# A change to a kernel

A Trainium2 kernel in Tile. Each change is traced through the code before it is run; then its result is given, and at the end why.

## The reference

~~~python
import numpy as np
import jax
import jax.numpy as jnp
def _softmax(x, axis=-1):
    return jax.nn.softmax(x, axis=axis)
def _gelu(x):
    return jax.nn.gelu(x, approximate=True)
def _silu(x):
    return jax.nn.silu(x)
def _sigmoid(x):
    return jax.nn.sigmoid(x)
def _layernorm(x, axis=-1, eps=1e-05):
    m = jnp.mean(x, axis=axis, keepdims=True)
    v = jnp.var(x, axis=axis, keepdims=True)
    return (x - m) / jnp.sqrt(v + eps)
def _scatter_add(tgt, idx, src, axis=0):
    return tgt.at[idx].add(src)
def _segment_sum(src, seg, n):
    return jax.ops.segment_sum(src, seg, n)
kernel_name = 'mk_gnn_preln_d1_gnn_r8_1a4c0d'
def setup_inputs(seed: int=0):
    np.random.seed(seed)
    _w = jnp.asarray
    def _rec_inputs():
        import jax
        import jax.numpy as jnp
        _gk = jax.random.key(seed)
        x = -0.0005121 + 1.001 * jax.random.normal(jax.random.fold_in(_gk, 1), (6250, 64), jnp.float32)
        _s = jax.random.randint(jax.random.fold_in(_gk, 2), (100000,), 0, 6250, jnp.int32)
        _d = jax.random.randint(jax.random.fold_in(_gk, 3), (100000,), 0, 6250, jnp.int32)
        _loop = jnp.arange(6250, dtype=jnp.int32)
        src = jnp.concatenate([_s, _d, _loop])
        dst = jnp.concatenate([_d, _s, _loop])
        _o = jnp.argsort(dst, stable=True)
        src = src[_o]
        dst = dst[_o]
        edge_attr_64 = -8.16379e-05 + 0.999858 * jax.random.normal(jax.random.fold_in(_gk, 12), (206250, 64), jnp.float32)
        return (x, src, dst, edge_attr_64)
    x, src, dst, edge_attr_64 = _rec_inputs()
    def _L0_gnn_setup():
        import jax, jax.numpy as jnp
        import numpy as np
        N_NODES = 6250
        N_EDGES = 200000
        HID = 64
        key = jax.random.key(seed)
        ks = jax.random.split(key, 8)
        node_feat = jax.random.normal(ks[0], (N_NODES, HID), dtype=jnp.float32)
        edge_feat = jax.random.normal(ks[1], (N_EDGES, HID), dtype=jnp.float32)
        src = jax.random.randint(ks[2], (N_EDGES,), 0, N_NODES, dtype=jnp.int32)
        dst = jax.random.randint(ks[3], (N_EDGES,), 0, N_NODES, dtype=jnp.int32)
        s1 = 1.0 / np.sqrt(HID)
        s2 = 1.0 / np.sqrt(2 * HID)
        W1 = jax.random.uniform(ks[4], (HID, 2 * HID), jnp.float32, -s1, s1)
        b1 = jax.random.uniform(ks[5], (2 * HID,), jnp.float32, -s1, s1)
        W2 = jax.random.uniform(ks[6], (2 * HID, HID), jnp.float32, -s2, s2)
        b2 = jax.random.uniform(ks[7], (HID,), jnp.float32, -s2, s2)
        return {'node_feat': node_feat, 'edge_feat': edge_feat, 'src': src, 'dst': dst, 'W1': W1, 'b1': b1, 'W2': W2, 'b2': b2}
    _L0_gnn_all = _L0_gnn_setup()
    _L0_gnn_in = {k: v for k, v in _L0_gnn_all.items() if k in ('W1', 'b1', 'W2', 'b2')}
    del _L0_gnn_all
    return {'x': x, 'src': src, 'dst': dst, 'edge_attr_64': edge_attr_64, 'L0_gnn_W1': _L0_gnn_in['W1'], 'L0_gnn_b1': _L0_gnn_in['b1'], 'L0_gnn_W2': _L0_gnn_in['W2'], 'L0_gnn_b2': _L0_gnn_in['b2']}
def reference(x, src, dst, edge_attr_64, L0_gnn_W1, L0_gnn_b1, L0_gnn_W2, L0_gnn_b2):
    import jax
    import jax.numpy as jnp
    def _L0_gnn_ref(node_feat, edge_feat, src, dst, W1, b1, W2, b2):
        import jax, jax.numpy as jnp
        import numpy as np
        N_NODES = 6250
        N_EDGES = 200000
        HID = 64
        msg = node_feat[src] + edge_feat
        agg = jax.ops.segment_sum(msg, dst, num_segments=node_feat.shape[0])
        h = jax.nn.relu(agg @ W1 + b1)
        return h @ W2 + b2
    h = jnp.maximum(_layernorm(x, axis=-1), 0.0)
    x = x + _L0_gnn_ref(h, edge_attr_64, src, dst, L0_gnn_W1, L0_gnn_b1, L0_gnn_W2, L0_gnn_b2)
    return x
_drawn_inputs = setup_inputs
def setup_inputs(seed=0):
    import zlib
    import numpy as np
    out = dict(_drawn_inputs(seed))
    spreads = {}
    factors = {'L0_gnn_b1': 7.07, 'L0_gnn_b2': 3.761}
    for name, (base, spread) in spreads.items():
        noise = np.random.default_rng([zlib.crc32(name.encode()), seed]).standard_normal(out[name].shape)
        drawn = base * np.exp(spread * noise) if base else spread * noise
        out[name] = jnp.asarray(drawn.astype(out[name].dtype))
    for name, factor in factors.items():
        out[name] = (out[name] * factor).astype(out[name].dtype)
    return out
~~~

## The kernel

This version passes the check below. Parts that the changes do not touch are left out, as marked.

~~~python
import struct
from contextlib import ExitStack
import concourse.bass as bass
import concourse.tile as tile
from concourse import mybir
from concourse.bass import ds
from concourse.masks import make_identity
from concourse._compat import with_exitstack
F32 = mybir.dt.float32
BF16 = mybir.dt.bfloat16
I32 = mybir.dt.int32
I16 = mybir.dt.int16
# ... lines 13 to 16 left out
OP = mybir.AluOpType
AX = mybir.AxisListType
PSUM = bass.MemoryType.PSUM
P = 128
N = 6250
E = 206250
D = 64
# ... lines 24 to 26 left out
J = 8
G = -(-E // (P * J))
GN = 256
GB = 2
W = 42
CN = 42
JQ = 4
JP = 3
CT = JQ * JP
# ... lines 36 to 38 left out
WQ = 18
QP = 32
assert WQ <= QP and JQ * QP == 128 and QS[-1] + WQ == CN
# ... lines 42 to 48 stand in the diff
assert (E - (G - 1) * P * J) <= P * JL and J % JL == 0
HI = 49
LO_BITS = 7
DST_BITS = 13
V = 3
SLOTS = 127
# ... lines 55 to 61 stand in the diff
FRESH = 8
SC = ST * V
TURNS = (13, 8, 3)
# ... lines 65 to 67 left out
SECOND = (10, 11, 12, 13, 14, 15, 16)
PART = (0, 0, 12, 12, 24, 24, 36, 36, HI)
CHUNKS = ((9, 9), (11, 11), (13, 13))
# ... lines 71 to 85 stand in the diff
NWIN = TILES - NX
NS = NWIN * V
IC = -(-NWIN // P)
# ... lines 89 to 91 left out
CV = CN // V
assert NC * CN == NS and BN % CN == 0 and CV * V == CN and NX == CV
RC = P // JQ
NT = -(-NC // RC)
L1 = 256
NR = GN * P * J // L1 // P
Q1 = 64
QA = Q1 + P
assert Q1 % 32 == 0 and Q1 + 96 <= GA < QA
# ... lines 101 to 104 left out
WE = 4
MARK = 0x4300
DIGIT_BITS = 0x4200
# ... lines 108 to 121 stand in the diff
OPENING_US = 8.0
def four_bytes(byte):
    return struct.unpack("<f", bytes([byte] * 4))[0]
@with_exitstack
def gnn_kernel(ctx: ExitStack, tc: tile.TileContext, x, src_t, dst_t, dst_g, edge, w1, b1, w2, b2, out):
    nc = tc.nc
    start = [b * BN - (NX * V if b > SB else 0) for b in range(NW)] + [NS]
    while start[-1] < N:
        start.append(min(start[-1] + BN, N))
# ... lines 131 to 135 left out
    def columns_of_block(b):
        return BN if b < NW - 1 else BTL * V
    def block_of(n):
        b = min(n // STEPS, NW - 1)
        return b, n - b * STEPS
    consts = ctx.enter_context(tc.tile_pool(name="consts", bufs=1))
    dram = ctx.enter_context(tc.tile_pool(name="dram", bufs=1, space=bass.MemoryType.DRAM))
    ps = ctx.enter_context(tc.tile_pool(name="ps", bufs=2, space=PSUM))
    work = ctx.enter_context(tc.tile_pool(name="work", bufs=2))
    small = ctx.enter_context(tc.tile_pool(name="small", bufs=1))
    table = dram.tile([HI * P, D], F32, name="table")
    packed = dram.tile([QA * P * J, 1], I32, name="packed")
    packed_1 = dram.tile([(Q1 + 1) * P * J, 1], I32, name="packed_1")
    agg = consts.tile([P, ACOLS], F32, name="sums")
    h2 = consts.tile([P, HI, 2 * D], F32R, name="h2")
    kq = consts.tile([P, 2, R, 2, 2], BF16, name="kq")
    kv = consts.tile([P, R, 2, 2], BF16, name="kv")
    hotb = consts.tile([P, HOTS, HT, (WS + WL) * A8], I32, name="hotb")
    late = ctx.enter_context(tc.tile_pool(name="late", bufs=1))
    pools = [tc.tile_pool(name=n, bufs=1, reuse_waits="tile") for n in ("lists", "other")]
# ... lines 156 to 169 stand in the diff
    nc.gpsimd.memset(xl[:, HI - 1, :], 0.0)
    thirds = [(0, 16), (16, 32), (32, HI)]
    def load_x(k, queue):
        h0, h1 = thirds[k]
        h1 = min(h1, HI - 1)
        queue.dma_start(xl[:, h0:h1, :], x[h0 * P:h1 * P, :].rearrange("(h l) d -> l h d", l=P))
# ... lines 176 to 180 left out
    starts = small.tile([1, NT * RC], F32, name="starts")
    nc.vector.memset(starts, 0.0)
    ones = consts.tile([P, P], F32, name="ones")
# ... lines 184 to 190 stand in the diff
    srcl = pr.tile([P, 2, P, J], I32, name="srcl")
    for part, z in ((srcl[Q1:Q1 + 32, 0], zero[Q1:Q1 + 32]), (srcl[96:, 1], zero[96:])):
        nc.scalar.activation(part.rearrange("q p j -> q (p j)"), z.to_broadcast([32, P * J]), AF.Copy,
                             bias=float(FAR << DST_BITS))
    HW = V * P
    iota_hw = small.tile([P, IC + 1], F32, name="iota_hw")
    nc.gpsimd.iota(iota_hw, pattern=[[HW, IC + 1]], base=0, channel_multiplier=0,
                   allow_small_or_imprecise_dtypes=True)
    iota_v = pr.tile([P, P], F32, name="iota_v")
    nc.gpsimd.iota(iota_v, pattern=[[V, P]], base=-HW, channel_multiplier=0,
                   allow_small_or_imprecise_dtypes=True)
    nfirst = small.tile([P, IC], F32, name="nfirst")
    nc.gpsimd.iota(nfirst, pattern=[[HW, IC]], base=0, channel_multiplier=V,
# ... lines 204 to 208 left out
    iota = consts.tile([P, WR], F32, name="iota")
    nc.gpsimd.iota(iota, pattern=[[1, WR]], base=0, channel_multiplier=0,
# ... lines 211 to 218 left out
    for k, of in enumerate((1.0 - W, 0.5, WQ - 0.5)):
        nc.gpsimd.memset(edge_w[:, k:k + 1], of)
    needed = small.tile([1, GP], F32, name="needed")
    nc.gpsimd.iota(needed, pattern=[[31, GP]], base=NEED_P, channel_multiplier=0,
                   allow_small_or_imprecise_dtypes=True)
    begins_i = pr.tile([P, NC], I32, name="begins_i")
# ... lines 225 to 231 stand in the diff
    iota_q = small.tile([P, CQ], I16, name="iota_q")
    nc.gpsimd.iota(iota_q, pattern=[[CN, CQ]], base=CN - 1, channel_multiplier=0)
    select = consts.tile([P, W], F32, name="select")
    nc.gpsimd.memset(select, 1.0)
    for q in range(JQ):
# ... lines 237 to 241 left out
    below = small.tile([P, P], BF16, name="below")
    nc.gpsimd.affine_select(below, onesb, pattern=[[1, P]], compare_op=OP.is_gt, fill=0.0,
                            base=0, channel_multiplier=-1)
# ... lines 245 to 258 stand in the diff
    less = pr.tile([P, NR, P], BF16, tag="less", name="less")
    nc.vector.tensor_tensor(less, rest.unsqueeze(2).to_broadcast([P, NR, P]),
                            iota_v.unsqueeze(1).to_broadcast([P, NR, P]), op=OP.is_lt)
    pf = ps.tile([P, IC], F32, tag="po", name="pf", bufs=1)
    for c in range(NR):
        nc.tensor.matmul(pf, minus, from_hw[:, c, :IC], start=(c == 0), stop=False)
# ... lines 265 to 273 stand in the diff
    nhalf = small.tile([P, IC], F32, name="nhalf")
    nc.vector.tensor_scalar(nhalf, nfirst, -1.0, 0.5, op0=OP.mult, op1=OP.add)
    inside = small.tile([P, PC + 1], F32, name="inside")
# ... lines 277 to 289 left out
    first_i = small.tile([P, IC], I32, name="first_i")
    rows_of = {}
    def fetch_row(i):
        at = rows_at + i * L1 if i < 11 else squares_at + (i - 11) * L1
        rows_of[i] = agg[:, at:at + L1].bitcast(I32)
        gather(rows_of[i], dst_g.rearrange("q h (r k) -> (q h r) k", k=L1), row_i[:, i:i + 1])
    def seek(i0, n):
        for i in range(i0, i0 + n):
            nc.scalar.activation(agg[:, junk_at:junk_at + L1 // 2].bitcast(BF16), rows_of[i], AF.Sign,
                                 bias=nhalf[:, i:i + 1], accum_out=first[:, i, 1:2])
    def place(i0, n):
        to = first[:, i0:i0 + n, 0]
        nc.vector.scalar_tensor_tensor(to, first[:, i0:i0 + n, 1], -0.5, middle[:, i0:i0 + n],
                                       op0=OP.mult, op1=OP.add)
        nc.vector.tensor_tensor(first_i[:, i0:i0 + n], to, limit[:, i0:i0 + n], op=OP.min)
    rel = consts.tile([P, NT * RC, JQ, JP], BF16, name="rel")
    dst_p = consts.tile([P, GP, J], I32, name="dst_p")
    rel_p = dst_p.bitcast(F32)
    base_i = consts.tile([1, GP], I32, name="base_i")
    row2 = small.tile([P, GP], F32, name="row2")
    starts_i = small.tile([1, NC], I32, name="starts_i")
    cols = small.tile([P, NT + 1], F32, name="cols")
    cols_i = small.tile([P, NT], I32, name="cols_i")
# ... lines 313 to 320 left out
    def chunk_rows(c0, c1):
        px = known.pop(("s", c0))
        s = starts[:, c0:c1]
        nc.vector.tensor_scalar(s, px[:1, :c1 - c0], float(G * P * J - CE), None, op0=OP.min)
        nc.vector.tensor_copy(starts_i[:, c0:c1], s)
    def chunk_quarters(t0, t1):
        n = (t1 - t0) * RC
        assert n <= JP * RC
        quarters = late.tile([P, JP * RC, JQ], F32, tag="dstq", bufs=2, name="quarters")[0:1, :n]
        nc.vector.tensor_tensor(quarters, starts[:, t0 * RC:t1 * RC].unsqueeze(2).to_broadcast([1, n, JQ]),
                                row_e.unsqueeze(1).to_broadcast([1, n, JQ]), op=OP.add)
        known["q", t0] = quarters
    def chunk_columns(t0, t1, tag="po", bufs=1):
        px = ps.tile([P, NT + 1], F32, tag=tag, name="pcols", bufs=bufs)
        quarters = known.pop(("q", t0))
        rows = [(t, quarters[:, (t - t0) * RC:(t - t0 + 1) * RC, :]) for t in range(t0, t1)]
        if t0 == 0:
            rows.append((NT, row_n))
        for t, of in rows:
# ... lines 340 to 388 left out
    def load(u):
        for k in range(GB):
            load_chunk(u, k)
    hot_of = {}
    by_node = {}
# ... lines 394 to 402 left out
        at = (i * GB + c) * D
# ... lines 404 to 412 left out
        by_node[b] = spare["by_node"]
        nc.vector.tensor_copy(by_node[b][:, :n], bank[:, :n])
    def ring_runs(b, a, z):
        if b % 2 == 0:
            return [(a, z, a)]
        own = FRESH * SC
# ... lines 419 to 432 left out
    def tiles_of(g):
        return J if g < G - 1 else JL
    to_add = []
    done_at = [0] * G
    def add_sums():
        for g, pa in to_add:
            done_at[g] = max(made)
            to = agg[:, ds(bases.pop(g), W)]
# ... lines 441 to 448 left out
    def sum_group(g, tiles):
        b = g % GB
        pa = bank[:, 512 - GB * W:].rearrange("p (b w) -> p b w", b=GB)[:, b, :]
        hot = hot_g.pop(g)
# ... lines 453 to 470 left out
    def norm_mean(k):
        h0, h1 = thirds[k]
        nc.vector.tensor_reduce(mean[:, h0:h1], xh[:, h0:h1], AX.X, OP.add)
    def norm_center(k):
        h0, h1 = thirds[k]
        nc.vector.scalar_tensor_tensor(xh[:, h0:h1], wide(mean, h0, h1), -1.0 / D, xh[:, h0:h1], op0=OP.mult, op1=OP.add)
        part = agg[:, squares_at + h0 * D:squares_at + h1 * D].rearrange("p (h d) -> p h d", d=D)
        nc.scalar.activation(part, xh[:, h0:h1], AF.Square)
        squares[k] = part
    def norm_var(k):
        h0, h1 = thirds[k]
        nc.vector.tensor_reduce(var[:, h0:h1], squares.pop(k), AX.X, OP.add)
    def norm_root():
        nc.vector.tensor_scalar(var, var, 1.0 / D, EPS, op0=OP.mult, op1=OP.add)
        nc.scalar.activation(t, var, AF.Sqrt)
    def norm_scale():
# ... lines 487 to 489 left out
        nc.vector.tensor_scalar(t, t, -0.5, 1.5, op0=OP.mult, op1=OP.add)
        nc.vector.tensor_tensor(rs, rs, t, op=OP.mult)
    def norm_h(k):
        h0, h1 = thirds[k]
        nc.vector.scalar_tensor_tensor(xh[:, h0:h1], xh[:, h0:h1], 0.0, wide(rs, h0, h1), op0=OP.max, op1=OP.mult)
        nc.sync.dma_start(table.rearrange("(l h) d -> l h d", l=P)[:, h0:h1, :], xh[:, h0:h1])
    uppers = {}
    def split_upper(k):
        h0, h1 = thirds[k]
        at = squares_at + 4 * L1 + h0 * D
        upper = agg[:, at:at + (h1 - h0) * D].rearrange("p (h d) -> p h d", d=D)
        nc.vector.tensor_scalar(upper.bitcast(I32), xh[:, h0:h1].bitcast(I32), -4096, None, op0=OP.bitwise_and)
        nc.scalar.activation(h2[:, h0:h1, :D], upper, AF.Copy)
        uppers[k] = upper
    def split_lower(k):
        h0, h1 = thirds[k]
        nc.vector.tensor_tensor(h2[:, h0:h1, D:], xh[:, h0:h1], uppers.pop(k), op=OP.subtract)
    def clear(k, n):
        c = start[SB + 1]
        a, z = c + (ACOLS - c) * k // n, c + (ACOLS - c) * (k + 1) // n
        nc.scalar.activation(agg[:, a:z], zero.to_broadcast([P, z - a]), AF.Copy)
# ... lines 511 to 515 left out
    parts = [(0, Q1), (Q1, GA)]
    srcf = src.bitcast(F32)
    pts = {}
    def src_turn(k):
        a, z = parts[k]
        nc.scalar.activation(srcf[:, a * J:z * J], src[:, a * J:z * J], AF.Copy)
# ... lines 522 to 524 left out
    def src_copy(k):
        a, z = parts[k]
        nc.scalar.activation(srcl[:z - a, k], pts[k][:z - a].rearrange("q j p -> q p j"), AF.Copy)
# ... lines 528 to 537 left out
    nc.sync.dma_start(src[:, Q1 * J:], src_t[:, Q1 * J:GA * J])
    nc.sync.dma_start(dstn[:, 1], dst_rows[Q1:QA])
    norm_mean(1)
# ... lines 541 to 547 stand in the diff
    seek(0, 2)
    norm_var(0)
    place(0, 2)
    norm_center(2)
    norm_var(1)
    seek(2, 2)
# ... lines 554 to 556 left out
    seek(4, 3)
    nc.scalar.activation(row2, pe, AF.Copy)
    w1s = consts.tile([P, HID], F32, name="w1s")
    nc.sync.dma_start(w1s[:D, :], w1)
    nc.sync.dma_start(w1s[D:, :], w1)
    w2s = consts.tile([HID, D], F32, name="w2s")
# ... lines 563 to 565 left out
    b2s = consts.tile([NP, D], F32, name="b2s")
    nc.sync.dma_start(b2s, b2.partition_broadcast(NP))
    src_p = consts.tile([P, GP * J], I32, name="src_p")
    nc.sync.dma_start(src_p, src_t[:, GA * J:])
    nc.sync.dma_start(dst_p, dst_t.rearrange("p (g j) -> p g j", j=J)[:, GA:, :])
    for e in range(J // JL):
        part, of = slice(e * P * JL // J, (e + 1) * P * JL // J), slice((G - 1) * J + e * JL, (G - 1) * J + (e + 1) * JL)
        nc.sync.dma_start(src_p[part, (GP - 1) * J:(GP - 1) * J + JL], src_t[:P * JL // J, of])
        nc.sync.dma_start(dst_p[part, GP - 1, :JL], dst_t[:P * JL // J, of])
    src_copy(1)
    def table_rows(index, tmp):
        nc.vector.tensor_scalar(tmp, index, LO_BITS, None, op0=OP.logical_shift_right)
        nc.vector.tensor_scalar(index, index, P - 1, None, op0=OP.bitwise_and)
        nc.vector.scalar_tensor_tensor(index, index, float(HI), tmp, op0=OP.mult, op1=OP.add)
    def find_groups():
        nc.vector.tensor_scalar(base_i, row2[0:1, :], 0.0, float(N - 1), op0=OP.max, op1=OP.min)
        nc.vector.tensor_tensor(rel_p, dst_p, row2.unsqueeze(2).to_broadcast([P, GP, J]), op=OP.subtract)
    words_of = {}
    def fetch_words(i0, n, p, index):
        words_of[i0] = late.tile([P, 2, P], I32, name="words", bufs=2)
# ... lines 586 to 591 left out
    def unpack(i0, n, p, base, checked):
        words = words_of.pop(i0)[:p, :n]
        code = late.tile([P, 3, 2, 2, P], I16, name="code")
        both = code[:p, 0, :, :n]
# ... lines 596 to 602 stand in the diff
            nc.vector.tensor_scalar(both[:, 1], low, LO_BITS, (1 << DST_BITS - LO_BITS) - 1,
                                    op0=OP.logical_shift_right, op1=OP.bitwise_and)
            nc.vector.tensor_scalar(node, words, DST_BITS, None, op0=OP.logical_shift_right)
        def offsets():
            for i in range(n):
                nc.vector.tensor_scalar(near[:, i], node[:, i], base[:, i:i + 1], float(V),
                                        op0=OP.subtract, op1=OP.min)
            nc.vector.tensor_scalar(near, near, -1.0, 1.0, op0=OP.max, op1=OP.add)
        def inside_of():
            nc.vector.tensor_scalar(near, near, V, None, op0=OP.bitwise_and)
            nc.vector.tensor_scalar(other[:checked, :, :SLOTS], near[:checked, :, :SLOTS], 0.0, 0.0, op0=OP.is_gt,
                                    op1=OP.add, accum_out=inside[:checked, at_k:at_k + 1])
# ... lines 615 to 632 left out
    def turn_values(i, p):
        code = unpacked.pop(i)
# ... lines 635 to 638 left out
    def in_ring(cols):
        for a, z, col in cols:
            while a < z:
# ... lines 642 to 644 left out
    def key_copies(i, q, cols):
        pk = turned["k", i] if q == 0 else turned.pop(("k", i))
        for a, n, at in in_ring(cols):
            nc.scalar.activation(
                kq[:, q, at:at + n].rearrange("s i k o -> s (i k) o"),
                pk[:, q, a:a + n].rearrange("s i k -> s (i k)").unsqueeze(2).to_broadcast([P, 2 * n, 2]),
                AF.Copy)
    def value_powers(i, cols):
        pw = turned.pop(("v", i))
        for a, n, at in in_ring(cols):
            nc.scalar.activation(
                kv[:, at:at + n].rearrange("s i k o -> s (i k) o"),
                pw[:, a:a + n].rearrange("s i k -> s (i k)").unsqueeze(2).to_broadcast([P, 2 * n, 2]),
                AF.Copy)
# ... lines 659 to 664 left out
    def unpack_pair(i0):
        n = min(2, IC - i0)
        return unpack(i0, n, P, nfirst[:, i0:i0 + n], min(P, NWIN - i0 * P) if n == 1 else P)
# ... lines 668 to 696 left out
    def second_picks():
        flag, ends, prk = flags["flag"], flags["ends"], flags.pop("rank")
        fl = small.tile([P, 4, IC], F32, name="fl")
        rank, one = fl[:, 0, :], fl[:, 1, :]
        of = fl[:, 2:4, :].rearrange("p a i -> p i a")
        nc.vector.tensor_scalar(of[:, :, 0], nfirst, float(V), None, op0=OP.add)
        nc.vector.tensor_scalar(of[:, :, 1], ends[:, :IC], float(SLOTS), float(EA), op0=OP.add, op1=OP.min)
        nc.vector.tensor_scalar(one, nfirst, float(DUMP), None, op0=OP.subtract)
        nc.vector.scalar_tensor_tensor(rank, prk, 1.0, flag, op0=OP.add, op1=OP.mult)
        pick = late.tile([P, IC, NX], F32, tag="part", name="pick")
        nc.vector.tensor_tensor(pick, rank.unsqueeze(2).to_broadcast([P, IC, NX]),
                                iota[:, 1:NX + 1].unsqueeze(1).to_broadcast([P, IC, NX]), op=OP.is_equal)
        flags["pick"], flags["of"], flags["one"] = pick, of, one
    def second_words():
        pick, of, one = flags["pick"], flags["of"], flags["one"]
        pxn = ps.tile([P, 2 + NX], F32, tag="po", name="pxn", bufs=1)
        px, pn = pxn[:, :2], pxn[:, 2:]
        for i in range(IC):
            nc.tensor.matmul(px[:NX, :], pick[:, i, :], of[:, i, :], start=(i == 0), stop=(i == IC - 1))
# ... lines 716 to 718 left out
    def second_found():
        px, pn = flags.pop("found")
        second_i = small.tile([NX, 1], I32, name="second_i")
        nc.vector.tensor_copy(second_i, px[:NX, 1:2])
        nc.vector.tensor_scalar(second_b, px[:NX, 0:1], float(V), None, op0=OP.subtract)
        nc.vector.tensor_scalar(second_n, pn[:1, :], float(DUMP), float(DUMP), op0=OP.add, op1=OP.min)
        flags["i"] = second_i
    def second_fetch():
        queue.insert(0, (WORDS_US / 2, lambda: fetch_words(2 * PC, 1, NX, [flags.pop("i")[:, :]])))
# ... lines 728 to 731 left out
    def outside(k):
        over = ps.tile([P, 512], F32, tag="po", name="over", bufs=1)[:, :GP * J]
# ... lines 734 to 742 left out
    def limits():
        nc.vector.tensor_reduce(sums_of[:, 0:1], bad[:, :2], AX.X, OP.add)
        nc.vector.tensor_reduce(sums_of[:, 1:2], inside, AX.X, OP.add)
        nc.vector.tensor_reduce(sums_of[:, 2:3], bad[:, 2:], AX.X, OP.add)
# ... lines 747 to 751 left out
    odd_i = small.tile([1, 1], I32, name="odd_i")
    def limits_found():
        pb = known.pop("b")
        nc.vector.tensor_scalar(found[:, 0:1], pb[:1, 0:1], 0.0, None, op0=OP.is_gt)
        nc.vector.tensor_scalar(found[:, 1:2], pb[:1, 1:2], float(EA), None, op0=OP.not_equal)
        nc.vector.tensor_scalar(found[:, 2:3], pb[:1, 2:3], 2.0 * EA, None, op0=OP.not_equal)
# ... lines 758 to 764 stand in the diff
    def encode(k):
        c, n = k * EB % R, min(EB, TILES - k * EB)
        at = work.tile([P, EB, 2, A8], BF16, name="at", bufs=1)
        of = work.tile([P, EB, 2, WE], BF16, name="of", bufs=1)
        for to, iota_k, m, key in ((at, iota_a, A8, kq[:, 0]), (of, iota_w, WE, kq[:, 1])):
            nc.vector.tensor_tensor(
                to[:, :n].rearrange("s i k (m o) -> s (i k) m o", o=2),
# ... lines 772 to 774 left out
        pairs_of = of[:, :n].rearrange("s i k (m o) -> s (i k) m o", o=2)
        nc.vector.tensor_tensor(pairs_of, pairs_of, kv[:, c:c + n].rearrange("s i k o -> s (i k) o").unsqueeze(2)
                                .to_broadcast([P, 2 * n, WE // 2, 2]), op=OP.mult)
        codes[k] = at, of
    def rows_of_tiles(j):
        if j * HT >= TILES:
            return
        at, of = codes[j * HT // EB]
        o, n = j * HT % EB, min(HT, TILES - j * HT)
        hot = hotb[:, j % HOTS]
        for k, c, m in ((0, 0, WS), (1, WS * A8, WL)):
            nc.vector.tensor_tensor(
                hot[:SLOTS, :n, c:c + m * A8].rearrange("s i (w a) -> s i w a", a=A8),
                at[:SLOTS, o:o + n, k].unsqueeze(2).to_broadcast([SLOTS, n, m, A8]),
                of[:SLOTS, o:o + n, k, :m].unsqueeze(3).to_broadcast([SLOTS, n, m, A8]), op=OP.mult)
        hots[j] = hot.bitcast(F8)
    def count(n):
        t0 = (n - 1) * ST
        m = min(PAIR, TILES - t0)
        pc = ps.tile([P, 1024], F32, tag="pc", name="pc")
        for j in range(m):
            hot = hots[(t0 + j) // HT][:, (t0 + j) % HT]
            nc.tensor.matmul(pc[:, j * WPC:j * WPC + HI], hot[:, :P], hot[:, P:P + HI], start=True, stop=True)
        b, s = block_of(n - 1)
        own = HI - (BY_VECTOR if n == NSTEP - 1 else 0)
        of = pc.bitcast(U8).rearrange("p (m h k) -> p h m k", h=WPC, k=4)
# ... lines 801 to 807 stand in the diff
        if a == 0:
            pvs[b] = ps.tile([P, 512], F32, tag="pv", name="pv")[:, :columns_of_block(b)]
        c = ring_from(b)
        for h in range(a, z):
            nc.tensor.matmul(pvs[b], h2[:, h, :], ring[:, h, c:c + columns_of_block(b)], start=(h == 0), stop=(h == HI - 1))
    after = consts.tile([P, HI * D], F32, tag="x", name="after")
    XB = 4
    spare = {}
    at = [0]
    def cut(n):
        at[0] += n
        assert at[0] <= HI * D
        return after[:, at[0] - n:at[0]]
    kept = [(b, min(b + XB, NW), b // XB % 2) for b in range(0, NW, XB)] + [(NW, NB, 2)]
    xs = [cut(n * 2 * D)[:NP].rearrange("p (b k d) -> p b k d", b=n, k=2) for n in (XB, XB, NB - NW)]
# ... lines 823 to 825 left out
    spare["by_node"] = cut(BN // CN * D)
    tail = cut(NX * V)
    hids.append(spare["by_node"][:, :BN])
    hots_p = [cut(J * W) for _ in range(GB)]
    hids.append(hots_p[0][:, :BN])
    spare["hotp"] = [a.rearrange("p (j w) -> p j w", j=J) for a in hots_p]
    SECONDS = [(SB + 1) * STEPS + FRESH + 1 + 4 * k for k in range(-(-NX // 2))]
    def add_products(b):
        pv = pvs.pop(b)
        n = nodes(b)
        for a, z, c in at_columns(b, 0, n):
            to = agg[:, start[b] + a:start[b] + z]
            if b <= SB:
                nc.vector.tensor_copy(to, pv[:, c:c + z - a])
            else:
                nc.vector.tensor_tensor(to, to, pv[:, c:c + z - a], op=OP.add)
        if b == SB:
            for a, z, c in at_columns(b, n, n + NX * V):
                nc.vector.tensor_copy(tail[:, a - n:z - n], pv[:, c:c + z - a])
    def add_seconds(k):
        n = min(2, NX - k)
        node = nc.values_load_multi_w_load_instructions(
            second_n[0:1, k:k + n], engines=[mybir.EngineType.DVE], min_val=0, max_val=DUMP,
            skip_runtime_bounds_check_because="sums of a node's number and 0, at most DUMP by a min")[1]
        for j in range(n):
            to = agg[:, ds(node[j], V)]
            nc.vector.tensor_tensor(to, to, tail[:, (k + j) * V:(k + j + 1) * V], op=OP.add)
    def residual(g):
# ... lines 854 to 856 left out
        while b < b1:
            z = b + 1
            while z < b1 and pairs[z] == pairs[b]:
                z += 1
            to = xs[slot][:, b - b0:z - b0]
            if pairs[b] < NP:
                nc.vector.memset(to[pairs[b] // 64 * 64:], 0.0)
            nc.sync.dma_start(to[:pairs[b]], x[start[b]:start[z], :].rearrange("(b p k) d -> p b k d", p=pairs[b], k=2))
            b = z
    def add_b2(g):
# ... lines 867 to 869 left out
        to = xs[slot][:, :b1 - b0].rearrange("p b k d -> p (b k) d")
        nc.vector.tensor_tensor(to, to, b2s.unsqueeze(1).to_broadcast([NP, n, D]), op=OP.add)
# ... lines 872 to 874 left out
    def mlp_hidden(b, k=0):
        n = start[b + 1] - start[b]
        made[b >= NW] = start[b + 1]
# ... lines 878 to 881 left out
    def mlp_product(b, k=0):
        hid = outs[b]
        po = ps.tile([P, 2, D], F32, tag="pc" if k else "po", name="po", bufs=2 if k else 1)
# ... lines 885 to 887 left out
    def mlp_add(b):
        assert b in biased
        y = xs_of[b][:pairs[b]]
        nc.vector.tensor_tensor(y, outs.pop(b)[:pairs[b]], y, op=OP.add)
    def mlp_store(b):
# ... lines 893 to 898 stand in the diff
        rows = edge[g * P * J:g * P * J + P * n, :].rearrange("(p e j) d -> e p (j d)", e=J // n, j=n)
        for e in range(J // n):
            nc.sync.dma_start(parts_of[g][e * P * n // J:(e + 1) * P * n // J, :n].rearrange("p j d -> p (j d)"),
                              rows[e])
# ... lines 903 to 913 stand in the diff
        while queue and pool[0] <= us:
# ... lines 915 to 925 stand in the diff
    for i in range(7, IC):
        fetch_row(i)
    norm_scale()
    for f in unpack_pair(0):
        f()
    turn(0, P, columns(0))
    place(2, 5)
# ... lines 933 to 937 left out
    chunk_starts(0, 2 * RC, "pc", 2)
    encode(0)
    rows_of_tiles(0)
    chunk_rows(0, 2 * RC)
    chunk_quarters(0, 2)
    chunk_columns(0, 2, "pc", 2)
    seek(7, 4)
    pools[0].__exit__(None, None, None)
    ring = ctx.enter_context(pools[1]).tile([P, HI, (STEPS + FRESH) * SC], F32R, name="ring")
    def first_loads():
# ... lines 948 to 962 stand in the diff
        87: [lambda: chunk_starts(2 * RC, NC)],
        89: [lambda: chunk_rows(2 * RC, NC)],
        90: [lambda: chunk_quarters(2, NT)],
# ... lines 966 to 973 stand in the diff
    for n in range(2 * RP):
        before.setdefault(106 + 14 * n, []).append(lambda n=n: inside_rel(n))
    for k in range(3):
        before.setdefault(SPLITS[k], []).append(lambda k=k: split_upper(k))
        before.setdefault(SPLITS[k] + 1, []).append(lambda k=k: split_lower(k))
    for n, f in zip(SECOND, (second_ends, second_flags, second_ranks, second_picks, second_words, second_found, second_fetch)):
        before.setdefault(n, []).append(f)
    def deadline(c):
        return c // EB * EB // ST - EB // ST + AHEAD - 1
    turns = {}
    tops = {}
    def encoded(n):
        return ((n - AHEAD) * ST // EB + 2) * EB
    def unpack_later(n, f):
        fs = []
        before.setdefault(n, []).append(lambda: fs.extend(f()))
        for k in range(4):
            before.setdefault(n + k, []).append(lambda k=k: fs[k]())
    def turn_later(n, i, p, cols):
        for k, f in TURN:
            (turns if f in "kv" else tops).setdefault(n + k, []).append(
                {"k": lambda: turn_keys(i, p), "v": lambda: turn_values(i, p), "0": lambda: key_copies(i, 0, cols),
                 "1": lambda: key_copies(i, 1, cols), "p": lambda: value_powers(i, cols)}[f])
    for i in range(1, IC):
        c0, c1 = columns(i)[0][2], columns(i)[-1][2] + columns(i)[-1][1] - columns(i)[-1][0]
# ... lines 999 to 1007 stand in the diff
    assert n + TURN[-1][0] <= deadline(SX)
    unpack_later(n - 4, lambda: unpack(2 * PC, 1, NX, second_b, NX))
    turn_later(n, 2 * PC, NX, [(0, NX, SX)])
    for t in range(1, NT):
        n = 78 + 14 * t
        before.setdefault(n, []).append(lambda t=t: t > 1 and queue.insert(0, (GATHER_US, lambda: fetch_dst(t))))
        n = 33 if t == 1 else 87 + 14 * t
        before.setdefault(n, []).append(lambda t=t: chunk_nodes(t))
        before.setdefault(n + 2 + (t > 1), []).append(lambda t=t: chunk_turn(t))
    def clock(n):
        return n * HEAD_US if n < STEPS else STEPS * HEAD_US + (n - STEPS) * STEP_US
    for g in range(len(kept)):
        n = 40 + 4 * g if g < 2 else 94 if kept[g][2] == 2 else XB * g * STEPS + 10
        before.setdefault(n, []).append(lambda g=g: residual(g))
        before.setdefault(min(n + 12, NSTEP - 1), []).append(lambda g=g: add_b2(g))
# ... lines 1023 to 1025 left out
    def at_step(step, f, *a):
        later.setdefault(step, []).append(lambda: f(*a))
    def mlp(m, n, late):
        for k, f in zip((0, late, late + 1, late + 2), (mlp_hidden, mlp_product, mlp_add, mlp_store)):
            at_step(n + k, f, m)
# ... lines 1031 to 1037 stand in the diff
        if b < NW - 1:
# ... lines 1039 to 1045 stand in the diff
            add_sums()
            for m in range(NW + 1, NB):
                if (start[m + 1] + 30) * (E / N) <= upto * P * J and m not in queued:
                    queued.add(m)
                    ready.append(m)
        at_step(n, f)
    assert len(PART) == FRESH + 1
    for n in range(NSTEP):
        b, s = block_of(n)
        for f in tops.get(n, []) + before.get(n, []):
# ... lines 1056 to 1058 left out
        if n % (HT // ST) == 0:
            rows_of_tiles(n // (HT // ST) + 1)
        if n % (EB // ST) == AHEAD and n // (EB // ST) * EB + EB < TILES:
            encode(n // (EB // ST) + 1)
        if b and 1 <= s < FRESH:
            products(b - 1, PART[s], PART[s + 1])
        if b and s == FRESH:
            add_products(b - 1)
            if b - 1 > SB:
                ready.append(b - 1)
# ... lines 1069 to 1072 left out
                ready[:0] = range(SB + 1)
        if s in LAYERS and ready:
            mlp(ready.pop(0), n, LAYERS[s])
# ... lines 1076 to 1082 stand in the diff
                add_later(n + 5)
            if n == 3:
                pool[0] = clock(n - 1) + OPENING_US
            pool_until(clock(n) + LAND_US)
    pool_until(2 * NSTEP * STEP_US)
    for n in sorted(later):
        for f in later[n]:
            f()
    add_sums()
    b = NW - 1
    take_sums(b)
    ends = [m for m in range(NW + 1, NB) if m not in queued and
            (start[m + 1] + 30) * (E / N) <= h_next * P * J] + ready
    queued.update(ends)
    pieces = [lambda: [chunk_place(u) for u in of_block[b]]]
    ends = sorted(ends + [m for m in range(NW, NB) if m not in queued])
    queued.update(ends)
# ... lines 1100 to 1110 stand in the diff
    assert all(m < NW for m in ends[:early])
    for m in ends[:early]:
        pieces += layers_of(0, m)
    pieces += [lambda g=g: last_group(g) for g in rest]
    pieces.append(add_sums)
# ... lines 1116 to 1127 left out
    for g in range(GA, G):
        assert done_at[g] <= 31 * (g - GA) + NEED_P, (g, done_at[g], 31 * (g - GA) + NEED_P)
    order.__exit__(None, None, None)
    odd = nc.values_load(odd_i, min_val=0, max_val=4)
    with tc.If(odd > 0):
        nc.vector.memset(agg, 0.0)
        firsts_of = hotb[:, 0].rearrange("p i w -> p (i w)")[:, :G].bitcast(F32)
        bases_of = hotb[0:1, 1].rearrange("p i w -> p (i w)")[:, :G]
        top = small.tile([P, 2, 2], F32, name="top")
        dst4 = [work.tile([P, P * J // 2], I32, tag="feat", bufs=FEATS, name="dst4") for _ in range(4)]
        for k in range(4):
            nc.sync.dma_start(dst4[k], dst_g[:, k // 2, k % 2 * (P * J // 2):(k % 2 + 1) * (P * J // 2)])
        wides = [work.tile([1, G], dt, tag="hotf", name="wides") for dt in (F32, I32)]
        for which in (OP.min, OP.max):
# ... lines 1142 to 1144 left out
            diag2 = work.tile([P, P, 2], F32, tag="pfeat", bufs=ROWS, name="diag2")
# ... lines 1146 to 1149 left out
            if which == OP.min:
                nc.vector.tensor_copy(firsts_of, pe2[:, :G])
                nc.vector.tensor_scalar(bases_of, firsts_of[0:1, :], 0.0, float(N - 1), op0=OP.max, op1=OP.min)
        nc.vector.tensor_tensor(wides[0], pe2[0:1, :G], firsts_of[0:1, :], op=OP.subtract)
        nc.vector.tensor_scalar(wides[1], wides[0], float(WR), None, op0=OP.add)
# ... lines 1155 to 1161 stand in the diff
            index = work.tile([P, J], I32, name="index", bufs=1)
            nc.sync.dma_start(index, src_t[:, ds(g * J, J)])
            index_hi = work.tile([P, J], I32, name="index_hi", bufs=1)
            table_rows(index, index_hi)
            dst_1 = work.tile([P, J], I32, name="dst_1", bufs=1)
            nc.sync.dma_start(dst_1, dst_t[:, ds(g * J, J)])
            left = work.tile([P, J], F32, name="left", bufs=1)
            nc.vector.tensor_tensor(left, dst_1, firsts_of[:, ds(g, 1)].to_broadcast([P, J]), op=OP.subtract)
            for j in range(J):
                gather(hsrc[:, j, :], table[:, :], index[:, j:j + 1])
            first_n = nc.values_load(bases_of[0:1, ds(g, 1)], engines=[mybir.EngineType.DVE],
# ... lines 1173 to 1179 stand in the diff
                pr2 = ps.tile([D, WR], F32, tag="po", name="pr2", bufs=1)
                for j in range(J):
                    nc.tensor.matmul(pr2, feat[:, j, :], hot[:, j, :], start=(j == 0), stop=False)
                    nc.tensor.matmul(pr2, hsrc[:, j, :], hot[:, j, :], start=False, stop=(j == J - 1))
                at_n = nc.s_assert_within(first_n + w * WR, 0, N + W - 1)
                nc.vector.tensor_tensor(agg[:D, ds(at_n, WR)], agg[:D, ds(at_n, WR)], pr2, op=OP.add)
# ... lines 1186 to 1192 left out
def kernel(x, src, dst, edge_attr_64, L0_gnn_W1, L0_gnn_b1, L0_gnn_W2, L0_gnn_b2):
# ... lines 1194 to 1197 left out
    src_t = np.full(G * P * J, N, src.dtype)
# ... lines 1199 to 1201 left out
    edge_p = np.zeros((G * P * J, D), edge.dtype)
    edge_p[:E] = edge
    def by_tiles(a):
        return np.ascontiguousarray(a[:G * P * J].reshape(G, P, J).transpose(1, 0, 2).reshape(P, G * J))
# ... lines 1206 to 1217 left out
    args = [nc.dram_tensor(f"in_{k}", a.shape, mybir.dt.from_np(a.dtype), kind="ExternalInput").ap()
            for k, a in arrays.items()]
    args.append(nc.dram_tensor("out_y", (N, D), F32, kind="ExternalOutput").ap())
# ... lines 1221 to 1224 left out
~~~

## The check

Each version is built for the chip and then run in the instruction-level simulator with its race detector on. The run must end, and the outputs must be finite and agree with the reference within bounds. A version can fail by a data race, a semaphore race, a deadlock, NaN or inf, wrong values, a read of memory that it has not written, or a refusal by the build. The simulator fills memory that was never written with NaN and refuses most reads of bytes that still belong to an earlier tile. Tile gives a tile its slot at its first write; tiles of one tag take their slots in the order in which the code first writes them, while other ready work may be reordered; a deadlock over slots is found when the kernel is built. The race detector takes semaphore waits and drains, with what follows from them, as order. Queue order serves between TensorE's matmuls and transposes, except in the row-tile case below; on another engine it does not order a compute instruction's write after an earlier compute instruction's read, whatever the distance. It also counts as data races, when nothing orders them, two engines on one PSUM bank and 32-partition quadrant, reads included; two matmuls from different row tiles of one tiling mode into one bank and quadrant; and two Pool instructions in which different Q7 cores both read or both write the same 16 partitions, the cores being counted from each operand's start partition. A wait on an engine's compute instruction covers its earlier compute instructions. Most reads of SBUF or PSUM bytes last written under another tensor's name are refused, padding included.

## Change 1, to the kernel above

~~~diff
--- before.py
+++ after.py
@@ -42,7 +42,7 @@
 WR = 64
 WR_BITS = 6
 ACOLS = N + W + WR
-GP = 20
+GP = 30
 GA = G - GP
 EA = GA * P * J
 JL = 4
@@ -55,7 +55,7 @@
 NX = 14
 BT = 84
 BN = V * BT
-NW = 23
+NW = 22
 SB = 3
 ST = 6
 STEPS = BT // ST
@@ -71,15 +71,16 @@
 FEATS = 6
 FIRST_CHUNKS = ((13, 13), (14, 14), (14, 14))
 FIRST_HOT_AT = (11, 12, 14)
-LAST_CHUNKS = ((5, 5), (9, 9))
+LAST_CHUNKS = ((4, 4), (6, 6))
 HOT_AT = (3, 6, 10)
+LAST_HOT_AT = (2, 4)
 TAKE = 0
 PLACE = 3
 GROUPS = (1, 3)
 LAST_GROUPS = (1, 5)
 LAYERS = {11: 2, 5: 2}
 BY_VECTOR = 24
-BTL = 56
+BTL = 42
 PAIR = 2 * ST
 WPC = 64
 TILES = (NW - 1) * BT + BTL
@@ -108,14 +109,14 @@
 ONE = 0x3c
 TOP = 0x60
 HOTS = 3
-ROWS = 3
+ROWS = 2
 EB = 36
 HT = 18
 R = 7 * EB
 assert EB % HT == 0 and HT % ST == 0 and 32 * WS == P and 32 * WL >= HI and STEPS % 2 == 0 and FRESH % 2 == 0
 HEAD_US = 1.7
 STEP_US = 1.04
-GATHER_US = 2.0
+GATHER_US = 1.3
 WORDS_US = 1.7
 LAND_US = 4.0
 NEED_P = N - 31 * GP - 6
@@ -156,14 +157,14 @@
     pr = pools[0].__enter__()
     order = tc.manual_schedule()
     order.__enter__()
-    firsts_i = small.tile([P, NR], I32, name="firsts_i")
+    firsts_i = pr.tile([P, NR], I32, name="firsts_i")
     nc.sync.dma_start(firsts_i.unsqueeze(2), dst_g.rearrange("q h (r k) -> q (h r) k", k=L1)[:, :, 0:1])
     src = pr.tile([P, GA * J], I32, name="src")
     dstn = pr.tile([P, 2, P * J], I32, name="dstn")
     dst_rows = dst_g.rearrange("q h k -> (q h) k")
     nc.scalar.dma_start(src[:, :Q1 * J], src_t[:, :Q1 * J])
     nc.sync.dma_start(dstn[:Q1 + 1, 0], dst_rows[:Q1 + 1])
-    firstp_i = small.tile([1, GP + GA % 2], I32, name="firstp_i")
+    firstp_i = pr.tile([1, GP + GA % 2], I32, name="firstp_i")
     nc.scalar.dma_start(firstp_i.rearrange("o (q h k) -> o q h k", h=2, k=1),
                         dst_g[GA // 2:G // 2, :, 0:1].unsqueeze(0))
     xl = consts.tile([P, HI, D], F32, tag="x", name="xl")
@@ -184,7 +185,7 @@
     nc.vector.memset(ones, 1.0)
     onesb = small.tile([P, P], BF16, name="onesb")
     nc.vector.memset(onesb, 1.0)
-    minus = small.tile([P, P], BF16, name="minus")
+    minus = pr.tile([P, P], BF16, name="minus")
     nc.vector.memset(minus, -1.0)
     root = small.tile([P, 1], F32, name="root")
     nc.scalar.activation(root, zero, AF.Sqrt)
@@ -225,7 +226,7 @@
     nc.gpsimd.iota(begins_i, pattern=[[CV, NC]], base=P, channel_multiplier=-1)
     row_e = small.tile([1, JQ], F32, name="row_e")
     nc.gpsimd.iota(row_e, pattern=[[CQ, JQ]], base=0, channel_multiplier=0, allow_small_or_imprecise_dtypes=True)
-    row_n = small.tile([1, RC, JQ], F32, name="row_n")
+    row_n = pr.tile([1, RC, JQ], F32, name="row_n")
     for q in range(JQ):
         nc.gpsimd.iota(row_n[:, :, q], pattern=[[CN, RC]], base=QS[q], channel_multiplier=0,
                        allow_small_or_imprecise_dtypes=True)
@@ -245,14 +246,14 @@
     squares_at, rows_at, junk_at = 0, HI * D, ACOLS - L1 // 2
     stat_at = rows_at + 11 * L1
     assert stat_at + 4 * HI <= junk_at
-    firsts = small.tile([P, NR], F32, name="firsts")
+    firsts = pr.tile([P, NR], F32, name="firsts")
     nc.vector.tensor_copy(firsts, firsts_i)
     from_hw = pr.tile([P, NR, IC + 1], BF16, name="from_hw")
     nc.vector.tensor_tensor(from_hw, firsts.unsqueeze(2).to_broadcast([P, NR, IC + 1]),
                             iota_hw.unsqueeze(1).to_broadcast([P, NR, IC + 1]), op=OP.is_ge)
-    n_hw = small.tile([P, NR], F32, name="n_hw")
+    n_hw = pr.tile([P, NR], F32, name="n_hw")
     nc.vector.tensor_reduce(n_hw, from_hw, AX.X, OP.add)
-    rest = small.tile([P, NR], F32, name="rest")
+    rest = pr.tile([P, NR], F32, name="rest")
     nc.vector.scalar_tensor_tensor(rest, n_hw, -float(HW), firsts, op0=OP.mult, op1=OP.add)
     in_hw = pr.tile([P, NR, IC], BF16, name="in_hw")
     nc.vector.tensor_tensor(in_hw, from_hw[:, :, :IC], from_hw[:, :, 1:], op=OP.subtract)
@@ -265,9 +266,9 @@
         nc.tensor.matmul(pf, less[:, c, :], in_hw[:, c, :], start=False, stop=(c == NR - 1))
     bank = ps.tile([P, 512], F32, name="bank", bufs=1)
     nc.vector.memset(bank, 0.0)
-    row = small.tile([P, IC], F32, name="row")
+    row = pr.tile([P, IC], F32, name="row")
     nc.vector.tensor_scalar(row, pf, float(P * NR - 1), 0.0, op0=OP.add, op1=OP.max)
-    row_i = small.tile([P, IC], I32, name="row_i")
+    row_i = pr.tile([P, IC], I32, name="row_i")
     nc.vector.tensor_copy(row_i, row)
     middle = small.tile([P, IC], F32, name="middle")
     nc.vector.tensor_scalar(middle, row, float(L1), float(L1 // 2), op0=OP.mult, op1=OP.add)
@@ -541,7 +542,7 @@
     norm_center(0)
     norm_center(1)
     norm_mean(2)
-    firstp = small.tile([1, GP], F32, name="firstp")
+    firstp = pr.tile([1, GP], F32, name="firstp")
     nc.vector.tensor_copy(firstp, firstp_i[:, GA % 2:])
     pe = ps.tile([P, GP], F32, tag="po", name="pe", bufs=1)
     nc.tensor.matmul(pe, ones[0:1, :], firstp, start=True, stop=True)
@@ -596,7 +597,7 @@
         low = words.bitcast(I16).rearrange("p i (s o) -> p i s o", o=2)[..., 0]
         node = late.tile([P, 2, P], I32, name="node")[:p, :n]
         near = late.tile([P, 2, P], I16, name="near")[:p, :n]
-        other = late.tile([P, 2, P], I16, name="other")[:p, :n]
+        other = node.bitcast(I16)
         at_k = (i0 + 1) // 2
         def fields():
             nc.vector.tensor_scalar(both[:, 0], low, P - 1, None, op0=OP.bitwise_and)
@@ -758,7 +759,7 @@
         nc.vector.tensor_reduce(found[:, 4:5], found[:, :4], AX.X, OP.add)
         nc.vector.tensor_copy(odd_i, found[:, 4:5])
     made = [0, 0]
-    NSTEP = -(-TILES // ST)
+    NSTEP = -(-TILES // PAIR) * 2
     codes = {}
     hots = {}
     AHEAD = 2
@@ -801,7 +802,9 @@
         for u, v, c in ring_runs(b, s * SC, s * SC + m * V):
             to = ring[:, :, c:c + v - u].rearrange("p h (m k) -> p h m k", k=V)
             u, v = u // V - s * ST, v // V - s * ST
-            nc.scalar.activation(to[:, :own], of[:, :own, u:v, :V], AF.Copy)
+            cuts = [0, PART[3], own] if s == STEPS - 2 else [0, own]
+            for h0, h1 in zip(cuts, cuts[1:]):
+                nc.scalar.activation(to[:, h0:h1], of[:, h0:h1, u:v, :V], AF.Copy)
             if own < HI:
                 nc.vector.tensor_copy(to[:, own:], of[:, own:HI, u:v, :V])
     def products(b, a, z):
@@ -893,6 +896,7 @@
         stored.add(b)
         nc.sync.dma_start(out[start[b]:start[b + 1], :].rearrange("(p k) d -> p k d", k=2), xs_of[b][:pairs[b]])
     parts_of = {}
+    rows_of_h = {}
     def load_h(g):
         parts_of[g] = work.tile([P, J, D], F32, name="pfeat", bufs=ROWS)
         n = tiles_of(g)
@@ -903,11 +907,12 @@
     queue = []
     pool = [0.0]
     def fetch_h(g):
-        if g not in parts_of:
-            load_h(g)
+        if g >= G:
+            return
+        rows_of_h[g] = work.tile([P, J, D], F32, name="hrows", bufs=ROWS)
         for j in range(tiles_of(g)):
             queue.append((GATHER_US, lambda j=j: gather(
-                parts_of[g][:, j, :], table[:, :], src_p[:, (g - GA) * J + j:(g - GA) * J + j + 1], OP.add)))
+                rows_of_h[g][:, j, :], table[:, :], src_p[:, (g - GA) * J + j:(g - GA) * J + j + 1])))
         queue.append((0.0, lambda: fetched.setdefault(g, pool[0])))
     fetched = {}
     def pool_until(us):
@@ -915,11 +920,16 @@
             cost, f = queue.pop(0)
             pool[0] += cost
             f()
+    def add_rows(g):
+        n = tiles_of(g)
+        to = parts_of[g][:, :n]
+        nc.vector.tensor_tensor(to, to, rows_of_h.pop(g)[:, :n], op=OP.add)
+        fetch_h(g + ROWS)
     def features_h(g):
         read_bases(g, 1)
         sum_group(g, parts_of.pop(g))
         if g + ROWS < G:
-            fetch_h(g + ROWS)
+            load_h(g + ROWS)
     fetch_pair(0)
     for g in range(GA, GA + 2):
         load_h(g)
@@ -948,15 +958,13 @@
         src_hi = late.tile([P, GP * J], I32, tag="part", name="src_hi")
         table_rows(src_p, src_hi)
         load(0)
-        for g in range(GA + 2, GA + ROWS):
-            load_h(g)
     before = {
         1: [lambda: norm_h(0), lambda: chunk_index(0, 2), lambda: fetch_dst(0), lambda: fetch_dst(1)],
         2: [lambda: norm_h(1), lambda: norm_h(2), lambda: [fetch_h(g) for g in range(GA, GA + ROWS)]],
         3: [first_loads, lambda: seek(11, 2)],
         4: [lambda: load(1)],
-        5: [lambda: seek(13, 2), lambda: load(2)],
-        6: [lambda: place(7, 8)],
+        5: [lambda: seek(13, IC - 13), lambda: load(2)],
+        6: [lambda: place(7, IC - 7)],
         8: [lambda: chunk_nodes(0)],
         9: [lambda: chunk_turn(0)],
         16: [find_groups],
@@ -966,8 +974,8 @@
         93: [lambda: chunk_columns(2, NT)],
         95: [lambda: chunk_index(2, NT)],
         100: [lambda: outside(0), lambda: outside(1)],
-        (NW - 1) * STEPS + 8: [limits],
-        (NW - 1) * STEPS + 9: [limits_found],
+        (NW - 1) * STEPS + 4: [limits],
+        (NW - 1) * STEPS + 6: [limits_found],
     }
     for k, n in enumerate(CLEARS):
         before.setdefault(n, []).append(lambda k=k: clear(k, len(CLEARS)))
@@ -999,9 +1007,10 @@
         n = min((n for n in range(deadline(c0) + 1 - TURN[-1][0]) if n % STEPS in (TURNS if i > 2 else (2,)) and c1 - R <= encoded(n)),
                 key=lambda n: (i > 2 and TURNS.index(n % STEPS), -n))
         if i > 1 and i % 2 == 0:
-            before.setdefault(max(n - 20, 3), []).append(lambda i=i: i > 2 and queue.insert(
+            k = 9 if i > 2 else 4
+            before.setdefault(max(n - k - 16, 3), []).append(lambda i=i: i > 2 and queue.insert(
                 0, (WORDS_US * 2, lambda: fetch_pair(i))))
-            unpack_later(n - 4, lambda i=i: unpack_pair(i))
+            unpack_later(n - k, lambda i=i: unpack_pair(i))
         assert n <= (NW - 1) * STEPS + 7
         turn_later(n, i, P, columns(i))
     n = 23
@@ -1031,7 +1040,7 @@
     for b in range(NW):
         n = b * STEPS
         for u, at_c, at_h in zip(of_block[b], FIRST_CHUNKS if b == 0 else CHUNKS if b < NW - 1 else LAST_CHUNKS,
-                                 HOT_AT if b else FIRST_HOT_AT):
+                                 FIRST_HOT_AT if b == 0 else HOT_AT if b < NW - 1 else LAST_HOT_AT):
             at_step(n + at_h, chunk_hot, u)
             for c in range(units[u][2]):
                 at_step(n + at_c[c], chunk_sum, u, c)
@@ -1039,7 +1048,7 @@
             at_step(n + STEPS + TAKE, take_sums, b)
             for u in of_block[b]:
                 at_step(n + STEPS + PLACE, chunk_place, u)
-    h_next = GA
+    h_next = added = GA
     def add_later(n):
         upto = h_next
         def f():
@@ -1076,7 +1085,10 @@
         for f in later.pop(n, []) + turns.pop(n, []):
             f()
         if n >= 3:
-            if s in (GROUPS if b < NW - 1 else LAST_GROUPS) and h_next < G and fetched.get(h_next, 1e9) + LAND_US <= clock(n + 2):
+            if added in parts_of and fetched.get(added, 1e9) + LAND_US <= clock(n):
+                add_rows(added)
+                added += 1
+            if s in (GROUPS if b < NW - 1 else LAST_GROUPS) and h_next < added:
                 group_hot(h_next)
                 at_step(n + 2, features_h, h_next)
                 h_next += 1
@@ -1100,11 +1112,17 @@
     rest = range(h_next, G)
     for g in rest[:GB]:
         group_hot(g)
+    for g in range(added, min(h_next + ROWS, G)):
+        add_rows(g)
+        pool_until(1e9)
     def last_group(g):
         add_sums()
         if g >= h_next + GB:
             group_hot(g)
         features_h(g)
+        if g + ROWS < G:
+            add_rows(g + ROWS)
+            pool_until(1e9)
     def layers_of(k, m):
         return [lambda: mlp_hidden(m, k % 3), lambda: mlp_product(m, k % 3), lambda: [mlp_add(m), mlp_store(m)]]
     early = len([m for m in ends if m < NW])
@@ -1155,7 +1173,7 @@
         nc.vector.tensor_scalar(wides[1], wides[1], WR_BITS, None, op0=OP.arith_shift_right)
         with tc.For_i(0, G, 1) as g:
             feat = work.tile([P, J, D], F32, tag="pfeat", bufs=ROWS, name="feat2")
-            hsrc = work.tile([P, J, D], F32, tag="pfeat", bufs=ROWS, name="hsrc")
+            hsrc = work.tile([P, J, D], F32, tag="hrows", bufs=ROWS, name="hsrc")
             nc.sync.dma_start(feat.rearrange("p j d -> p (j d)"),
                               edge.rearrange("(g p j) d -> g p (j d)", p=P, j=J)[ds(g, 1), :, :]
                               .rearrange("o p f -> (o p) f"))
@@ -1173,7 +1191,7 @@
                                      min_val=0, max_val=N - 1)
             more = nc.values_load(wides[1][0:1, ds(g, 1)], min_val=0, max_val=N // WR + 1)
             with tc.For_i(0, more, 1) as w:
-                hot = work.tile([P, J, WR], F32, tag="pfeat", bufs=ROWS, name="hotr")
+                hot = work.tile([P, J, WR], F32, tag="hrows", bufs=ROWS, name="hotr")
                 nc.vector.tensor_tensor(hot, left.unsqueeze(2).to_broadcast([P, J, WR]),
                                         iota.unsqueeze(1).to_broadcast([P, J, WR]), op=OP.is_equal)
                 nc.vector.tensor_scalar(left, left, float(WR), None, op0=OP.subtract)
~~~

### Trace

1. The hunks, in order.
   - `GP` 20→30. This moves `GA`, `EA`, `NEED_P` and the widths of `src_p`, `dst_p`, `row2`.
   - `NW` 23→22 and `BTL` 56→42, with new `LAST_CHUNKS` and `LAST_HOT_AT`.
   - `ROWS` 3→2 (tag `pfeat`), `GATHER_US` 2.0→1.3.
   - Small tiles move from `small` to `pr`.
   - `other` becomes a view of `node`.
   - `NSTEP` is rounded up to whole `PAIR`s.
   - In `count` the ACT copy into `ring` is cut in two at `s == STEPS - 2`.
   - `fetch_h` gathers into a new tag `hrows`, and `add_rows` adds it on the Vector engine.
   - `load_h` of later groups moves into `features_h`.
   - The `before` table changes: `seek`, `place`, `limits`, `limits_found`.
   - The unpack lead is 9 or 4 steps.
   - The last block's hot steps, the `added` counter and the tail's `add_rows` are new.
   - The fallback uses `hrows` for `hsrc` and `hotr`.

2. Group constants. G = ceil(206250/1024) = 202, so GA = 172 and EA = 176128. The assertion `Q1 + 96 <= GA < QA` gives 160 <= 172 < 192 and holds. `src_copy(1)` writes rows 0..107 of `srcl[:, 1]`, and rows 96.. were filled with FAR earlier, so all 128 are written. NEED_P = 6250-930-6 = 5314. Group 172 starts near node 172*1024/33 = 5337, 23 above the bound. The old value was 5624 against 5647, so the margin is kept.

3. Tile constants. TILES = 21*84+42 = 1806, NWIN = 1792, NS = 5376, IC = 14. NC = 5376/42 = 128, so `NC * CN == NS` holds, and NT = 4. `chunk_quarters(2, NT)` has n = 64 <= 96. `start[21]` = 21*252-42 = 5250, and 5250+126 = 5376 agrees with `BTL * V`. After it come 5628, 5880, 6132, 6250, so NB = 26. The third `xs` slot grows from 3 to 4 blocks. The printed cuts total 1536+384+42+672 = 2634 of 3136 elements. The lines that cut the first `hids` entry are left out; `k % 3` with two printed appends points to one entry of 252, which fits.

4. Does an even IC break the unpack? The pairs are i0 = 0, 2, ..., 12, each with n = 2. `at_k` runs 0..6. The second unpack with i0 = 2*PC = 14 gives at_k = 7, within `PC + 1` = 8 columns if PC is 7 (its line is left out). `seek(13, 1)` and `place(7, 7)` end at 13, and `fetch_row` runs 7..13. These agree.

5. `other = node.bitcast(I16)`: is `node` still needed when `other` is written? `fields` writes it, `offsets` reads it into `near`, and only then does `inside_of` write `other[..., :SLOTS]` as a throwaway output. The view has 256 int16 per row and 127 are used. The printed readers of `node` come earlier on the same engine, and Tile orders the overlap. Lines 615 to 632 are left out and could read `node`; nothing printed does.

6. Small tiles moved to `pr`. `pools[0].__exit__` comes after the head. `firsts_i`, `minus`, `rest`, `row_i` and `firstp` are read by the head only. `row_n` is read when `t0 == 0`, in `chunk_columns(0, 2, "pc", 2)`, before the exit. `row_i` is last read by `fetch_row(13)`, also before it. Closed.

7. `hrows` slots. `fetch_h(172)` and `fetch_h(173)` take the two slots. `add_rows(172)` reads slot 0, then calls `fetch_h(174)`, whose first gather follows in program order. `parts_of[174]` comes from `features_h(172)` after `sum_group`. `added in parts_of` keeps `add_rows(174)` from running earlier, and `h_next < added` keeps `group_hot` behind the add. A middle trip, g = 186, repeats this. In the tail, `add_rows(g + ROWS)` follows `features_h(g)`, which loads that group, and its gathers were flushed by `pool_until(1e9)`. For g = 201 both sides are 4 tiles wide and `fetch_h(203)` returns. The add has two SBUF inputs on partitions 0..127, a legal form starting in one quadrant. No cycle is seen.

8. Fallback: `feat` uses `pfeat`. `hsrc` and `hotr` share `hrows` with two slots while `hsrc` stays live across the inner loop. One slot each is enough.

9. `count` near the end. NSTEP = 151*2 = 302. `count(301)` has t0 = 1800 and m = 6, and `block_of(300)` = (21, 6), so columns 108..125 of 126 are written. `n == NSTEP - 1` still hits. The new cut is 0, 12, 49 for s = 12, which covers all rows.

10. Loop by hand over `for n in range(NSTEP)`. First trip with a full block behind it: n = 15..21 (b = 1, s = 1..7) runs `products(0, ...)` over PART, and n = 22 (s = 8) runs `add_products(0)`. Middle, b = 10: s = 8 at n = 148, reached. Last, b = 21: n = 294..301, so s = 0..7. `products(20, 36, 49)` runs at n = 301. Does `if b and s == FRESH` run for b = 21? It needs n = 302, which `range(302)` excludes. Before the change NSTEP was 318 and the last block started at 308, so s reached 9 and the branch ran at n = 316.

11. What depends on that branch: `add_products(b - 1)` and `ready.append(b - 1)`. For block 20 neither happens. Is it caught after the loop? The printed run goes `pool_until`, the flush of `later`, `add_sums()`, `b = NW - 1`, `take_sums(b)`, then `ends = [m for m in range(NW + 1, NB) ...] + ready`. Block 20 is below NW and not in `ready`. The next extension takes only `range(NW, NB)`. So `layers_of` never gets m = 20 from `ends`. Outside the fallback under `tc.If(odd > 0)`, its only other route is `mlp(ready.pop(0), ...)`, which also draws on `ready`.

12. Consequence: `mlp_store(20)` is the writer of `out[start[20]:start[21]]`, rows 4998..5249. Those 252 rows stay unwritten, and `pvs[20]` is never added into `agg`. Lines 1116 to 1127 are left out. They must finish block 21, and in the passing code block NW-2 had already been popped from `pvs` there, so an unconditional second call would have failed. A conditional one, or an assertion over `stored`, cannot be excluded.

13. Remaining places. `limits` at 298 and `limits_found` at 300 are below 302. The last chunk step is 294+6 = 300. `take_sums(20)` at 294 and `chunk_place` at 297 are reached. The `pv` tag has two slots: block 21 takes the slot of block 19, released by `add_products(19)` at n = 288. No slot deadlock arises.

14. Weighing. The `hrows` pipeline and the moved tiles close. The one fault found is on every schedule: the last block now has 8 steps while `FRESH` is 8, so block 20 loses its add and its output store. Unwritten memory is NaN, so the output should show NaN in 252 rows. An assertion in the left-out tail would turn this into a build refusal, and a conditional tail would save it; both are less likely on the printed lines.

Verdict before the run: it produces NaN or inf (chance of passing: 24 in 100).

### Result

The version produced NaN or inf.

~~~text
output 0 (6250, 64): relative error nan (under 2e-2 is asked for); farthest at (4998, 0): nan for -0.834047794342041; 16128 of 400000 elements are not finite
~~~

## Trying a fix

Steps 10 to 12 found it. The message's first bad row, 4998, is `start[20]`, and its 16128 elements are 252 rows of 64: block 20. A repair must run `add_products(20)` after `products(20, 36, 49)` at n = 301 and put 20 in `ready`.

~~~diff
--- before.py
+++ after.py
@@ -1072,5 +1072,5 @@
         if b and 1 <= s < FRESH:
             products(b - 1, PART[s], PART[s + 1])
-        if b and s == FRESH:
+        if b and s == min(FRESH, NSTEP - 1 - b * STEPS):
             add_products(b - 1)
             if b - 1 > SB:
~~~

For b = 21 the branch now runs at s = 7, after the last products; other blocks keep s = 8. Block 20 enters `ends` through `ready`, as block 21 did before the change, and `add_b2` has run by step 301. One risk is that the NaN hid wrong values: the last block is now odd, so it relies on the left-out lines of `ring_runs`, `ring_from` and `at_columns`. That the version built speaks mildly for them. Chance of passing: 75 in 100.

The patched version passed the check.

The run confirms that the one changed condition suffices for the check: all outputs are finite and within bounds, so the feared wrong values for an odd last block did not appear (the patched version was not run on a chip). It cures the fault, because block 20 now gets its add and its store. `GP`, `NW`, `BTL`, `hrows` and every other line of the change stay. That the left-out ring helpers handle block 21 remained a guess until the run.

## Why change 1 failed

The deciding rule comes from the code: an equality test on `s` fires only if the block has that step, so with `s == FRESH` the last block needs more than `FRESH` steps. In the kernel before the change, `BTL = 56` with `NW = 23` gave it 10, which protected the branch. A chip would be harmed too: the rows are never stored (not run).

The trace in hindsight. The forecast reached the real cause. Step 10 decided it, by running the last block by hand to step 301 against `FRESH`; step 11 closed the escape through `ends` and `ready`, and step 12 named the rows. Step 12 left open a conditional call or an assertion over `stored` in the left-out tail; the result settles that neither rescued the run nor refused the build. Steps 3, 4 and 5 rested on left-out lines for the first `hids` entry, `PC` and the readers of `node`. The patched version keeps those lines and passes, so none of the three broke the check.

To carry over. When a change shortens the last block of a software-pipelined loop, recount the loop's final step and check that every branch finishing the previous block, here `s == FRESH`, is still reached or has its work done after the loop.
